# Two-layer degree-normalised graph convolution with residuals and row normalisation

A Trainium2 kernel in raw Bass, and a series of changes to it. Each change is traced through the code, then its result is given.

The kernel computes two graph-convolution layers over 8192 nodes, held as 16 blocks of 512. `Plan` fixes at build time the order of the tile loads, of the takes that PE makes from them, and of the entries that act, dve and gpsimd run. Lower and near tiles are taken for layer 0 while the row degrees are still being formed; far tiles are at first only summed for the degree, and are taken for layer 0 in sweep 2 together with layer 1, which sweep 3 completes. sp loads tiles into reused slots, PE multiplies them into six PSUM banks, dve flushes and normalises, act sums far tiles, makes high parts and empties banks, and gpsimd takes powers and moves rows. Semaphore counts computed from the plan order everything, and the partial sums of rows 0 to 8 lie in feature blocks of `feat0` that are not yet written, from which they are spilled to DRAM.

## The inputs

The reference program's inputs, by name, type and shape:

~~~text
x: float32 [8192, 128]
adj: float32 [8192, 8192]
L0_gnn_W: float32 [128, 128]
L0_gnn_b: float32 [128]
L1_gnn_W: float32 [128, 128]
L1_gnn_b: float32 [128]
~~~

## The kernel

This version passes the check below. Parts that the changes do not touch are left out, as marked.

~~~python
from contextlib import ExitStack
import concourse.bass as bass
from concourse import mybir
P = 128
N = 8192
T = 512
Q = T // P
NB = N // T
TILE = Q * T
HALF = TILE // 2
HQ = Q // 2
NEAR = [3] * 12 + [2, 2, 2, 6]
FAR_PARTS = 4
OWN_SLOTS = 3
H_SLOTS, LENT1_SLOTS = 4, 14
SHORT_HELD = (5, 9, 10, 11, 12, 13)
LENT3_SLOTS = 6
RING = 4
MORE = 2
AHEAD = {1: 0, 2: 1, 3: 1}
BANKS = 6
W = P + 1
SPILLED, NAT_AT = 9, 7
NAT_BYTES = 16384
PANEL_TAIL = 3
FOLDED, SCALED, NEAR_EVERY, FLUSH_LAG = 2.0, 4.0, 1.2, 0.6
SPLIT_LAG = 2
SPLIT_EARLY = 3
PREPARE = 4
LASTING = 15
TURN_EVERY, TURN1_LAG, FEATURES1_LAG = 2, 3, 1
ROWS3 = [r for k in range(NB // 2) for r in (NB - 1 - k, k)]
ALU = mybir.AluOpType
ACT = mybir.ActivationFunctionType
AX = mybir.AxisListType
F32 = mybir.dt.float32
F32R = mybir.dt.float32r
def held(j):
    return min(j, NEAR[j])
def early(i, j):
    return i + held(j) >= j
def far_columns(i):
    return [j for j in range(i, NB) if not early(i, j)]
def far_width(i):
    return T * len(far_columns(i))
def far_pieces(i, t):
    width, out = far_width(i), []
    for q in range(Q):
        first, last = max(q * width, t * TILE), min((q + 1) * width, (t + 1) * TILE)
        if first < last:
            out.append((q, t - q * width // TILE, first - t * TILE, last - t * TILE))
    return out
def phase(r):
    near = [(1, r, j) for j in range(r, NB) if early(r, j)]
    far = [(0, r, t) for t in range(far_width(r) // T)]
    panel = [(1, i, r - 1) for i in range(r, NB)] if r else []
    half = len(far) // 2
    row = far[:half] + near + far[half:]
    if not panel:
        return row
    kept = min(PANEL_TAIL, len(panel) - 1)
    middle = panel[:len(panel) - kept]
    spread = sorted([((k + 0.5) / len(row), 1, e) for k, e in enumerate(row)] +
                    [((k + 0.5) / len(middle) if k else 0.3 / len(row), 0, e) for k, e in enumerate(middle)])
    return [e for _, _, e in spread] + panel[len(panel) - kept:]
def up(i):
    return NB - 1 - i
class Plan:
    def __init__(self):
        self.loads, self.row_end, self.phase_start = [], [], []
        for r in range(NB):
            self.phase_start.append(len(self.loads))
            self.loads += phase(r)
            needed = [n for n, (sweep, i, j) in enumerate(self.loads) if i == r]
            self.row_end.append(max(needed))
        self.loads += [(2, i, j) for i in reversed(range(NB - 1)) for j in reversed(range(i + 1, NB))]
        self.loads += [(3, i, j) for i in ROWS3 for j in reversed(range(i + 1))]
        number = {key: n for n, key in enumerate(self.loads)}
        self.takes, self.pe_before, self.degree_at = [], {}, []
        ready = [end + SCALED for end in self.row_end]
        steps = []
        for j in range(NB):
            steps.append((self.row_end[j] + FOLDED, 0, "row", j, j))
            for k in range(held(j) + 1):
                steps.append((ready[j] + NEAR_EVERY * k, 1, "near", j - k, j))
            for i in range(j + 1, NB):
                steps.append((max(number[(1, i, j)] + 0.5, ready[j]), 2, "panel", i, j))
        needs, order = [], []
        reached = 0
        for place, _, kind, i, j in sorted(steps):
            reached = max(reached, place)
            if kind == "row":
                self.pe_before.setdefault(len(self.takes), []).extend([("features0", j), ("degree", j)])
                self.degree_at.append(len(self.takes))
                continue
            needs.append(min(-int(-reached // 1), NB * NB - 1))
            order.append(reached)
            self.takes.append((number[(1, i, j)], i, j, (0,)))
        self.natives = len(self.takes)
        for sweep, i, j in self.loads[NB * NB:]:
            n = number[(sweep, i, j)]
            needs.append(max(n, needs[-1]))
            order.append(max(n, order[-1]))
            self.takes.append((n, i, j, (0, 1) if sweep == 2 and not early(i, j) else (1,)))
        self.end = len(self.takes)
        self.needs = needs
        self.row_takes = {i: [u for u in range(self.natives) if self.takes[u][1] == i] for i in range(NB)}
        self.left_takes = {i: [u for u in self.row_takes[i] if self.takes[u][2] < i] for i in range(NB)}
        for i in range(SPILLED):
            assert max(self.takes[u][2] for u in self.row_takes[i]) < i + NAT_AT
        self.group = []
        first, self.last = {}, {}
        for u, (n, i, j, layers) in enumerate(self.takes):
            of = {}
            for layer in layers:
                if u >= self.natives:
                    kind = "late0" if layer == 0 else ("right1" if j > i else "left1")
                    g = of[layer] = (kind, i)
                    first.setdefault(g, u)
                    self.last[g] = u
            self.group.append(of)
        self.first = first
        feature_needed = {}
        for u, (_, i, j, layers) in enumerate(self.takes):
            if 1 in layers:
                feature_needed.setdefault(j, u)
        self.late_rows = [i for i in reversed(range(NB)) if ("late0", i) in first]
        self.turn0, self.turn1, self.features1 = {}, {}, {}
        before = -TURN_EVERY
        for i in reversed(range(NB)):
            end = self.last[("late0", i)] if i in self.late_rows else self.row_takes[i][-1]
            need = feature_needed[i]
            before = self.turn0[i] = min(max(end + 2, before + TURN_EVERY), need)
            self.turn1[i] = min(before + TURN1_LAG, need)
            self.features1[i] = min(self.turn1[i] + FEATURES1_LAG, need)
        self.empty = {g: u + 1 for g, u in self.last.items()}
        self.turn_out = {}
        for m, i in enumerate(ROWS3):
            g = ("left1", i)
            if m >= 2:
                self.empty[g] = max(self.empty[g], self.turn_out[ROWS3[m - 2]])
            self.turn_out[i] = self.empty[g] + 1
            if m >= 1:
                self.turn_out[i] = max(self.turn_out[i], self.turn_out[ROWS3[m - 1]] + 2)
        for table, kind in ((self.turn0, "turn0"), (self.turn1, "turn1"), (self.features1, "features1")):
            for i in reversed(range(NB)):
                if kind != "turn0" or i in self.late_rows:
                    self.pe_before.setdefault(min(table[i], self.end), []).append((kind, i))
        for i in ROWS3:
            self.pe_before.setdefault(min(self.turn_out[i], self.end), []).append(("turn_out", i))
        self.bank, self.bank_turn = {}, {}
        ends, used = [-1] * BANKS, [0] * BANKS
        for g in sorted(first, key=lambda g: first[g]):
            b = min(range(BANKS), key=lambda b: ends[b])
            assert ends[b] <= first[g], (g, ends)
            self.bank[g], self.bank_turn[g] = b, used[b]
            ends[b] = self.empty[g]
            used[b] += 1
        self.visits_before = [max(v for v in range(2 * self.natives) if v % BANKS == b) + 1 for b in range(BANKS)]
        lo_order = []
        for u, (n, i, j, layers) in enumerate(self.takes):
            key = (order[u] + (FLUSH_LAG if u < self.natives else SPLIT_LAG), 0.3)
            lo_order.append(max(key, lo_order[-1] if lo_order else key))
        self.take_of = {n: u for u, (n, _, _, _) in enumerate(self.takes)}
        last_late0 = max(self.last[g] for g in self.last if g[0] == "late0")
        self.lent_again = last_late0
        holds = [None] * (OWN_SLOTS + LENT1_SLOTS + LENT3_SLOTS)
        self.slot, self.held_before = [], []
        for n, (sweep, i, j) in enumerate(self.loads):
            usable = list(range(OWN_SLOTS))
            if sweep < 2:
                usable += range(OWN_SLOTS, OWN_SLOTS + LENT1_SLOTS)
            if sweep == 3:
                usable += range(OWN_SLOTS + LENT1_SLOTS, OWN_SLOTS + LENT1_SLOTS + LENT3_SLOTS)
            def free_at(s):
                m = holds[s]
                if m is None:
                    return -1 if s < OWN_SLOTS + LENT1_SLOTS else needs[last_late0]
                if m not in self.take_of:
                    return m
                return needs[self.take_of[m]]
            def short(s):
                return s < OWN_SLOTS or s - OWN_SLOTS in SHORT_HELD
            fit = [s for s in usable if free_at(s) < n]
            assert fit, (n, self.loads[n], [free_at(s) for s in usable])
            lasting = sweep == 1 and j >= i and j >= LASTING
            s = min(fit, key=lambda s: (lasting and short(s), free_at(s), s))
            self.slot.append(s)
            self.held_before.append(holds[s])
            holds[s] = n
        def last_on(slots):
            return max([u for u in range(self.natives) if self.slot[self.takes[u][0]] - OWN_SLOTS in slots])
        self.feature_clear = {}
        for i in range(NB):
            over = [H_SLOTS + (o - NAT_BYTES) // (TILE * 4) for o in (i * T * 4, NB * T * 4 + i * T * 4) if o >= NAT_BYTES]
            self.feature_clear[i] = 2 * last_on(over) + 2 if over else 0
        first_use = {0: 2 * last_on(range(LENT1_SLOTS - 4, LENT1_SLOTS)) + 1, 2: 2 * last_on([0]) + 1,
                     3: 2 * last_late0 + 1}
        self.buffer, self.half_before, where = [], [], {}
        for u, (n, _, _, _) in enumerate(self.takes):
            sweep = self.loads[n][0]
            ring = [(0, b) for b in range(RING)] + ([(sweep, b) for b in range(MORE)] if sweep == 3 or u <= last_late0 else [])
            for half in range(2):
                if u < self.natives:
                    self.buffer.append(None)
                    self.half_before.append(None)
                    continue
                b = min(ring, key=lambda b: where.get(b, first_use[b[0]]))
                self.buffer.append(b)
                self.half_before.append(where.get(b, first_use[b[0]]))
                where[b] = 2 * u + half
        self.landings, seen = [], [0] * len(holds)
        self.summed, self.far_summed, total, far_total = [], [], 0, 0
        for n, (sweep, i, j) in enumerate(self.loads):
            seen[self.slot[n]] += 1
            self.landings.append(seen[self.slot[n]])
            first_of_more = sweep == 1 and j == i < NB - 1
            total += sweep == 1 and j >= i and not first_of_more
            far_total += sweep == 0
            self.summed.append(total + first_of_more)
            self.far_summed.append(far_total)
        inf = float("inf")
        def ahead(k, sub):
            return k + AHEAD[self.loads[self.takes[k][0]][0]] if sub and k < self.end else k
        def hi_key(k, sub):
            k = ahead(k, sub)
            return (order[k], 0.25, k, sub) if k < self.end else (inf, 0, k, sub)
        def lo_key(k, sub):
            k = ahead(k, sub)
            return (*lo_order[k], k, sub) if k < self.end else (inf, 0, k, sub)
        act, dve, pool = [], [], []
        for u in range(self.natives):
            dve.append((lo_key(u, 0), "flush", u))
        for u in range(self.natives, self.end):
            act.append((hi_key(u, 0) + (0,), "high", u))
            dve.append((lo_key(u, 0) + (0,), "low", u))
        for n in range(NB * NB):
            sweep, i, j = self.loads[n]
            if sweep == 0:
                act.append(((n, 0, 0, 0), "far", n))
            elif j >= i:
                dve.append(((n, 0, 0, 0), "sum", n))
        split_at = {}
        for u, (n, i, j, layers) in enumerate(self.takes):
            if u >= self.natives and 0 in layers:
                split_at.setdefault(j, max(u - SPLIT_EARLY, self.natives))
        self.splits = sorted(split_at, key=lambda j: split_at[j])
        for m, j in enumerate(self.splits):
            act.append((hi_key(split_at[j], 0) + (m + 1,), "split_high", j))
            dve.append((lo_key(split_at[j], 0) + (m + 1,), "split_low", j))
        for i in range(NB):
            row = self.row_end[i]
            dve.append(((row + 0.6, 0, 0, 0), "fold", i))
            dve.append(((row + FOLDED + 0.1, 0, 0, 0), "take_degree", i))
            pool.append(((self.degree_at[i], 0, 0), "root", i))
            dve.append(((row + SCALED - 0.8, 0, 0, 0), "make_scale", i))
            dve.append(((row + SCALED - 0.8, 1, 0, 0), "features0", i))
            if i < SPILLED:
                pool.append(((self.row_takes[i][-1] + 1, 1, 0), "store_nat", i))
        for g in self.last:
            k = self.empty[g]
            (act if g[0] in ("late0", "right1") else dve).append(
                ((hi_key if g[0] in ("late0", "right1") else lo_key)(k, 1), "empty_" + g[0], g[1]))
            if g[0] == "right1":
                pool.append(((k, 2, 0), "store_right1", g[1]))
        for i in reversed(range(NB)):
            k0, k1, k2 = self.turn0[i], self.turn1[i], self.features1[i]
            split = min(k0 + 1, k1)
            if i in self.late_rows:
                dve.append((lo_key(max(k0 - PREPARE, self.turn0[i + 1] + 1), 2), "prepare", i))
            dve.append((lo_key(k0, 3), "add_x", i))
            pool.append(((split, 4, 0), "rstd_x1", i))
            dve.append((lo_key(split, 5), "make_x1", i))
            act.append((hi_key(k1, 6), "x1_columns", i))
            act.append((hi_key(k2, 7), "features1_high", i))
            dve.append((lo_key(k2, 8), "features1_low", i))
            pool.append(((split, 5, 0), "store_x1", i))
            free = self.turn0[i + 2] if i + 2 < NB else self.degree_at[NB - 1]
            pool.append(((max(k0 - 5, free), 9, up(i)), "load_x", i))
        for m, i in enumerate(ROWS3):
            k = self.turn_out[i]
            dve.append((lo_key(k, 3), "add_x1", i))
            pool.append(((k + 1, 4, 0), "rstd_out", i))
            dve.append((lo_key(k + 1, 5), "make_shift", i))
            act.append((hi_key(k + 2, 5), "make_out", i))
            pool.append(((k + 2, 5, 0), "store_out", i))
            free = self.turn_out[ROWS3[m - 2]] if m >= 2 else self.features1[0]
            pool.append(((max(self.empty[("left1", i)] - 6, free), 9, m), "load_x1", i))
        self.act = [e[1:] for e in sorted(act)]
        self.dve = [e[1:] for e in sorted(dve)]
        self.pool = [e[1:] for e in sorted(pool)]
    def nth(self, engine, kinds):
        return {(kind, i): m for m, (kind, i) in enumerate(e for e in engine if e[0] in kinds)}
def gnn_kernel(
    nc: bass.Bass,
    x_rows: bass.AP,
    x_cols: bass.AP,
    adj_tiles: bass.AP,
    adj_far: bass.AP,
    w0: bass.AP,
# ... lines 301 to 307 left out
):
    plan = Plan()
    loads, takes, end = plan.loads, plan.takes, plan.end
    SLOTS = OWN_SLOTS + LENT1_SLOTS + LENT3_SLOTS
    with ExitStack() as ctx:
        def sem(name):
            return ctx.enter_context(nc.semaphore(name))
        top = [-(-nc.sbuf_base // 64) * 64]
        def at(offset, name, shape, dtype=F32):
            return nc.alloc_sbuf_tensor_at(name, shape, dtype, offset=offset)
        def take_bytes(nbytes):
            offset = top[0]
            top[0] += -(-nbytes // 64) * 64
            return offset
        def put(name, shape, dtype=F32):
            nbytes = 4
            for d in shape[1:]:
                nbytes *= d
            return at(take_bytes(nbytes), name, shape, dtype)
# ... lines 327 to 336 left out
        low_ring = {0: at(ring_at + RING * HALF * 4, "low0", [P, RING, HALF], F32R)}
        own = put("own", [P, OWN_SLOTS, TILE])
        lent1_h = at(high0_at, "lent1_h", [P, H_SLOTS, TILE])
        lent1 = at(feat1_at + NAT_BYTES, "lent1", [P, LENT1_SLOTS - H_SLOTS, TILE])
        lent3 = at(feat0_at, "lent3", [P, LENT3_SLOTS, TILE])
        offset = feat0_at + LENT3_SLOTS * TILE * 4
        high_ring[2] = at(high0_at, "high2", [P, MORE, HALF], F32R)
        low_ring[2] = at(feat0_at, "low2", [P, MORE, HALF], F32R)
# ... lines 345 to 349 left out
        scratch = take_bytes(8 * T * 4 + 64)
        run = at(scratch, "run", [P, TILE])
        rowsum = at(scratch + 16 * T, "rowsum", [P, T])
        x_t = at(scratch + 20 * T, "x_t", [P, 2, T])
# ... lines 354 to 383 left out
        def raw(n):
            s = plan.slot[n]
            if s < OWN_SLOTS:
                return own[:, s, :]
            s -= OWN_SLOTS
            if s < LENT1_SLOTS:
                return lent1_h[:, s, :] if s < H_SLOTS else lent1[:, s - H_SLOTS, :]
            return lent3[:, s - LENT1_SLOTS, :]
        def nat(i):
            if i < SPILLED:
                return feat0[:, (i + NAT_AT) * Q:(i + NAT_AT + 1) * Q, :]
            return nat_last[:, (i - SPILLED) * Q:(i - SPILLED + 1) * Q, :]
        def high(m):
            ring, b = plan.buffer[m]
            return high_ring[ring][:, b, :]
        def low(m):
            ring, b = plan.buffer[m]
            return low_ring[ring][:, b, :]
        acc = [ctx.enter_context(nc.psum_tensor(f"acc{b}", [P, T], F32)) for b in range(BANKS)]
        turned = ctx.enter_context(nc.psum_tensor("turned", [P, T], F32))
        mixed = ctx.enter_context(nc.psum_tensor("mixed", [P, T], F32))
# ... lines 405 to 433 left out
        visit_flushed = sem("visit_flushed")
        nat_stored = sem("nat_stored")
        prepared = sem("prepared")
        turn0_done = sem("turn0_done")
# ... lines 438 to 456 left out
        stage_at = plan.nth(plan.act, ("empty_right1",))
        late = {i: m for m, i in enumerate(plan.late_rows)}
        third = {i: m for m, i in enumerate(ROWS3)}
        def ring_of_x(i):
            r = up(i) % 2
            loaded = sum(16 * (2 if k < SPILLED else 1) for k in range(i, NB) if up(k) % 2 == r)
            return r, loaded
        def ring_of_x1(i):
            r = third[i] % 2
            before = ring_of_x(0 if up(0) % 2 == r else 1)[1]
            loaded = sum(16 * (2 if k != NB - 1 else 1) for k in ROWS3[:third[i] + 1] if third[k] % 2 == r)
            return r, before + loaded
        block = ctx.enter_context(nc.Block())
        @block.sync
        def _(sp):
            sp.dma_start(w_sb[:, :], w0).then_inc(const_landed, 16)
            sp.dma_start(b_sb[:, :], b0.partition_broadcast(P)).then_inc(const_landed, 16)
            for n, (sweep, i, j) in enumerate(loads):
                if n in plan.phase_start:
                    k = plan.phase_start.index(n)
                    if k >= 2:
                        sp.wait_ge(mixed0_done, k - 1)
                    sp.dma_start(x_t[:, k % 2, :], x_cols[:, k * T:(k + 1) * T]).then_inc(x_t_landed[k % 2], 16)
                m = plan.held_before[n]
                if m is not None:
                    if loads[m][0] == 0:
                        sp.wait_ge(far_summed, plan.far_summed[m])
# ... lines 484 to 487 left out
                    else:
                        sp.wait_ge(low_ready, 2 * (plan.take_of[m] - plan.natives) + 2)
                elif plan.slot[n] >= OWN_SLOTS + LENT1_SLOTS:
                    sp.wait_ge(halves_used, 2 * plan.lent_again + 2)
                source = adj_far[plan.far_summed[n] - 1] if sweep == 0 else adj_tiles[i, j]
                sp.dma_start(raw(n), source).then_inc(tile_landed[plan.slot[n]], 16)
        @block.gpsimd
        def _(pool):
# ... lines 496 to 499 left out
            pool.wait_ge(ident_ready, 1)
            nc.gpsimd.tensor_copy(ident_r[:, :], ident[:, :]).then_inc(ident_ready, 1)
            nc.gpsimd.memset(half[:, :, :], 0.5).then_inc(powers_ready, 1)
            nc.gpsimd.memset(minus_half[:, :], -0.5).then_inc(powers_ready, 1)
            pool.wait_ge(powers_ready, 2)
            def stored(i):
                m = stage_at[("empty_right1", i)]
                pool.wait_ge(sums_stored[m % 2], 16 * (m // 2 + 1))
            for kind, i in plan.pool:
                if kind == "store_right1":
                    m = stage_at[("empty_right1", i)]
                    pool.wait_ge(staged, m + 1)
                    pool.dma_start(sums_rows[i], stage[:, m % 2, :]).then_inc(sums_stored[m % 2], 16)
                elif kind == "store_nat":
                    pool.wait_ge(visit_flushed, 2 * plan.row_takes[i][-1] + 2)
                    if i > 0:
                        pool.wait_ge(nat_stored, 16 * i)
                    pool.dma_start(nat_rows[i], nat(i)).then_inc(nat_stored, 16)
                elif kind == "root":
                    pool.wait_ge(deg_ready, i + 1)
                    nc.gpsimd.tensor_tensor(root[:, :, :], deg[:, :, :], half[:, :, :], ALU.pow).then_inc(root_ready, 1)
                elif kind in ("rstd_x1", "rstd_out"):
                    pool.wait_ge(var_ready, norm[({"rstd_x1": "make_x1", "rstd_out": "make_shift"}[kind], i)] + 1)
                    nc.gpsimd.tensor_tensor(rstd[:, :], var[:, :], minus_half[:, :], ALU.pow).then_inc(rstd_ready, 1)
                elif kind == "load_x":
                    r, _ = ring_of_x(i)
                    if i >= NB - 2:
                        pool.wait_ge(scale_ready, NB)
                        if i == NB - 1:
                            pool.dma_start(w_sb[:, :], w1).then_inc(const1_landed, 16)
                            pool.dma_start(b_sb[:, :], b1.partition_broadcast(P)).then_inc(const1_landed, 16)
                    else:
                        pool.wait_ge(h_ready, up(i) - 1)
                    pool.dma_start(x_in[:, r], x_rows[i]).then_inc(x_landed[r], 16)
                    if i < SPILLED:
                        pool.wait_ge(nat_stored, 16 * SPILLED)
                        pool.dma_start(nat_in[:, r], nat_rows[i]).then_inc(x_landed[r], 16)
                elif kind == "store_x1":
# ... lines 538 to 559 left out
        def _(pe):
            for u in range(end + 1):
                for kind, i in plan.pe_before.get(u, []):
                    if kind == "features0":
# ... lines 564 to 572 left out
                    elif kind == "degree":
# ... lines 574 to 579 left out
                        mm.then_inc(degree_done, 1)
                    elif kind == "turn0":
                        pe.wait_ge(h_ready, up(i))
                        pe.wait_ge(sums0_ready, late[i] + 1)
                        for q in range(Q):
                            mm = nc.tensor.transpose(turned_q[:, q, :], late_t[:, q * P:(q + 1) * P], ident[:, :])
# ... lines 586 to 596 left out
                    elif kind == "features1":
# ... lines 598 to 603 left out
                        mm.then_inc(mixed1_done, 1)
                    elif kind == "turn_out":
                        if third[i] == 0:
                            pe.wait_ge(h_ready, NB)
# ... lines 608 to 613 left out
                        mm.then_inc(turn_out_done, 1)
                if u == end:
                    break
                n, i, j, layers = takes[u]
                if u < plan.natives:
                    pe.wait_ge(feat0_ready, j + 1)
# ... lines 620 to 632 left out
                for layer in layers:
# ... lines 634 to 639 left out
                    if layer == 0:
                        pe.wait_ge(split_ready, plan.splits.index(j) + 1)
                    else:
                        pe.wait_ge(feat1_ready, up(j) + 1)
                for half in range(2):
                    a_high, a_low = high(2 * u + half), low(2 * u + half)
                    pe.wait_ge(low_ready, 2 * (u - plan.natives) + half + 1)
                    if half == 1 and u == plan.last.get(("left1", i)):
                        bank = acc[plan.bank[("left1", i)]]
# ... lines 649 to 666 left out
        def _(act):
            for kind, i in plan.act:
# ... lines 669 to 688 left out
                elif kind == "split_high":
                    if i == plan.splits[0]:
                        act.wait_ge(halves_used, 2 * plan.natives)
                        act.wait_ge(tile_summed, plan.summed[-1])
                        act.wait_ge(far_summed, plan.far_summed[-1])
# ... lines 694 to 704 left out
                elif kind == "empty_late0":
# ... lines 706 to 710 left out
                    else:
                        act.wait_ge(turn0_done, late[i])
                    nc.scalar.copy(late_t[:, :], acc[b][:, :]).then_inc(bank_emptied[b], 1)
                    act.wait_ge(bank_emptied[b], plan.bank_turn[g] + 1)
                    act.sem_inc(sums0_ready, 1)
                elif kind == "make_out":
# ... lines 717 to 720 left out
                    else:
                        for r in range(2):
                            act.wait_ge(sums_stored[r], 16 * len([k for k in stage_at.values() if k % 2 == r]))
                    for q in range(Q):
                        ins = nc.scalar.activation(o[:, m % 2, q, :], h[:, q, :], ACT.Identity, bias=shift[:, q:q + 1],
# ... lines 726 to 739 left out
        def _(dve):
            taken = [0]
            def then(ins):
                taken[0] += 1
                ins.then_inc(dve_step, 1)
                dve.wait_ge(dve_step, taken[0])
# ... lines 746 to 750 left out
            def moments_of_h():
                for q in range(Q):
                    ins = nc.vector.bn_stats(stats[:, q, :], h[:, q, :])
                then(ins)
                for q in range(Q):
                    ins = nc.vector.bn_aggr(moments[:, q, :], stats[:, q, :])
                then(ins)
                nc.vector.tensor_scalar(var[:, :], moments[:, :, 1], 1e-5, None, ALU.add).then_inc(var_ready, 1)
            def normalise(m, dst, done):
                dve.wait_ge(rstd_ready, m + 1)
                for q in range(Q):
                    ins = nc.vector.tensor_scalar(dst[:, q, :], h[:, q, :], moments[:, q, 0:1], rstd[:, q:q + 1],
                                                  ALU.subtract, ALU.mult)
                ins.then_inc(done, 1)
            held_back = []
            for kind, i in plan.dve:
                if kind == "low":
                    n = takes[i][0]
                    for half in range(2):
                        m = 2 * i + half
                        dve.wait_ge(high_ready, m - 2 * plan.natives + 1)
                        nc.vector.tensor_tensor(low(m), raw(n)[:, half * HALF:(half + 1) * HALF],
                                                high(m).bitcast(F32), ALU.subtract).then_inc(low_ready, 1)
                elif kind == "sum":
                    held_back.append(i)
# ... lines 776 to 801 left out
                elif kind == "flush":
                    _, r, j, _ = takes[i]
                    before = [u for u in plan.row_takes[r] if u < i]
                    for half in range(2):
# ... lines 806 to 809 left out
                        if before:
                            dve.wait_ge(visit_flushed, 2 * before[-1] + half + 1)
                            ins = nc.vector.tensor_tensor(part, part, summed, ALU.add)
                        else:
# ... lines 814 to 838 left out
                elif kind == "features0":
                    dve.wait_ge(scale_ready, i + 1)
                    if i >= NAT_AT:
                        dve.wait_ge(nat_stored, 16 * (i - NAT_AT + 1))
                    nc.vector.memset(feat0[:, i * Q:(i + 1) * Q, P:W], 1.0)
                    for q in range(Q):
                        ins = nc.vector.tensor_scalar(feat0[:, i * Q + q, :P], biased[:, q, :],
                                                      scale[:, i, 0, q:q + 1], None, ALU.mult)
                    ins.then_inc(feat0_ready, 1)
                elif kind == "split_low":
                    k = plan.splits.index(i)
                    dve.wait_ge(split_high_ready, k + 1)
                    rows = slice(i * Q, (i + 1) * Q)
# ... lines 852 to 864 left out
                elif kind == "add_x":
                    r, loaded = ring_of_x(i)
                    if i in late:
                        dve.wait_ge(turn0_done, late[i] + 1)
                        dve.wait_ge(prepared, late[i] + 1)
                    else:
                        dve.wait_ge(x_landed[r], loaded)
# ... lines 872 to 874 left out
                    for q in range(Q):
                        ins = nc.vector.scalar_tensor_tensor(
                            out=h[:, q, :], in0=turned_q[:, q, :] if i in late else nat(i)[:, q, :P],
                            scalar=scale[:, i, 0, q:q + 1], in1=x_in[:, r, q, :], op0=ALU.mult, op1=ALU.add)
                    ins.then_inc(h_ready, 1)
# ... lines 880 to 907 left out
                elif kind == "add_x1":
# ... lines 909 to 922 left out
                    nc.vector.scalar_tensor_tensor(out=h[:, :, :], in0=z[:, :, :], scalar=0.0,
                                                   in1=x_in[:, r], op0=ALU.max, op1=ALU.add).then_inc(z_ready, 1)
                    dve.wait_ge(z_ready, 2 * m + 2)
                    moments_of_h()
                elif kind == "make_shift":
                    dve.wait_ge(rstd_ready, norm[(kind, i)] + 1)
                    if third[i] >= 1:
                        dve.wait_ge(out_ready, third[i])
                    nc.vector.scalar_tensor_tensor(out=shift[:, :], in0=moments[:, :, 0], scalar=-1.0, in1=rstd[:, :],
                                                   op0=ALU.mult, op1=ALU.mult).then_inc(shift_ready, 1)
def kernel(x, adj, L0_gnn_W, L0_gnn_b, L1_gnn_W, L1_gnn_b):
    import numpy as _np
    import concourse.bacc as _bacc
    from concourse.bass_utils import run_bass_kernel_spmd as _run
    arrays = {
        "x_rows": _np.ascontiguousarray(_np.asarray(x).reshape(NB, Q, P, P).transpose(0, 2, 1, 3)),
        "x_cols": _np.ascontiguousarray(_np.asarray(x).T),
        "adj_tiles": _np.ascontiguousarray(
            _np.asarray(adj).reshape(NB, T, NB, Q, P).transpose(0, 2, 4, 3, 1)).reshape(NB, NB, P, TILE),
        "adj_far": _np.concatenate([
            _np.concatenate([_np.asarray(adj)[i * T:(i + 1) * T, j * T:(j + 1) * T] for j in far_columns(i)], axis=1)
            .reshape(Q, P, far_width(i)).transpose(1, 0, 2).reshape(P, -1, TILE).transpose(1, 0, 2)
            for i in range(NB) if far_width(i)]),
        "w0": _np.ascontiguousarray(L0_gnn_W),
        "b0": _np.ascontiguousarray(L0_gnn_b),
        "w1": _np.ascontiguousarray(L1_gnn_W),
        "b1": _np.ascontiguousarray(L1_gnn_b),
    }
    nc = _bacc.Bacc("TRN2", target_bir_lowering=False, num_devices=1, dynamic_dma_scratch_size=8192)
    args = [nc.dram_tensor(name, a.shape, F32, kind="ExternalInput").ap() for name, a in arrays.items()]
    args.append(nc.dram_tensor("out_rows", (NB, P, Q, P), F32, kind="ExternalOutput").ap())
    args.append(nc.dram_tensor("x1_rows", (NB, P, Q, P), F32, kind="Internal").ap())
    args.append(nc.dram_tensor("sums_rows", (NB, P, T), F32, kind="Internal").ap())
    args.append(nc.dram_tensor("nat_rows", (SPILLED, P, Q, W), F32, kind="Internal").ap())
    gnn_kernel(nc, *args)
    r = _run(nc, [arrays], core_ids=[0])
    got = r.results[0]["out_rows"]
    return _np.ascontiguousarray(got.transpose(0, 2, 1, 3)).reshape(N, P)
~~~

## The check

Each version is built for the chip and then run in the instruction-level simulator with its race detector on. The run must end, and the outputs must be finite and agree with the reference within bounds. A version can fail by a data race (a PSUM bank conflict among them), a semaphore race, a deadlock, NaN or inf, wrong values, a read of memory that it has not written, or a refusal by the build. The simulator fills memory that was never written with NaN and refuses most reads of bytes that still belong to an earlier tile.

## Change 1, to the kernel above

This one passes the check and is taken as given; some later changes start from it.

~~~diff
--- before.py
+++ after.py
@@ -9,7 +9,7 @@
 TILE = Q * T
 HALF = TILE // 2
 HQ = Q // 2
-NEAR = [3] * 12 + [2, 2, 2, 6]
+NEAR = [3] * NB
 FAR_PARTS = 4
 OWN_SLOTS = 3
 H_SLOTS, LENT1_SLOTS = 4, 14
@@ -17,7 +17,7 @@
 LENT3_SLOTS = 6
 RING = 4
 MORE = 2
-AHEAD = {1: 0, 2: 1, 3: 1}
+AHEAD = {1: 0, 2: 0, 3: 1}
 BANKS = 6
 W = P + 1
 SPILLED, NAT_AT = 9, 7
@@ -39,10 +39,8 @@
     return min(j, NEAR[j])
 def early(i, j):
     return i + held(j) >= j
-def far_columns(i):
-    return [j for j in range(i, NB) if not early(i, j)]
 def far_width(i):
-    return T * len(far_columns(i))
+    return T * len([j for j in range(i, NB) if not early(i, j)])
 def far_pieces(i, t):
     width, out = far_width(i), []
     for q in range(Q):
@@ -183,7 +181,7 @@
                 return s < OWN_SLOTS or s - OWN_SLOTS in SHORT_HELD
             fit = [s for s in usable if free_at(s) < n]
             assert fit, (n, self.loads[n], [free_at(s) for s in usable])
-            lasting = sweep == 1 and j >= i and j >= LASTING
+            lasting = sweep == 1 and j >= i
             s = min(fit, key=lambda s: (lasting and short(s), free_at(s), s))
             self.slot.append(s)
             self.held_before.append(holds[s])
@@ -232,22 +230,19 @@
         for u in range(self.natives):
             dve.append((lo_key(u, 0), "flush", u))
         for u in range(self.natives, self.end):
-            act.append((hi_key(u, 0) + (0,), "high", u))
-            dve.append((lo_key(u, 0) + (0,), "low", u))
+            act.append((hi_key(u, 0), "high", u))
+            dve.append((lo_key(u, 0), "low", u))
         for n in range(NB * NB):
             sweep, i, j = self.loads[n]
             if sweep == 0:
                 act.append(((n, 0, 0, 0), "far", n))
             elif j >= i:
                 dve.append(((n, 0, 0, 0), "sum", n))
-        split_at = {}
-        for u, (n, i, j, layers) in enumerate(self.takes):
-            if u >= self.natives and 0 in layers:
-                split_at.setdefault(j, max(u - SPLIT_EARLY, self.natives))
-        self.splits = sorted(split_at, key=lambda j: split_at[j])
-        for m, j in enumerate(self.splits):
-            act.append((hi_key(split_at[j], 0) + (m + 1,), "split_high", j))
-            dve.append((lo_key(split_at[j], 0) + (m + 1,), "split_low", j))
+        self.splits = [j for j in reversed(range(NB)) if any(not early(i, j) for i in range(j))]
+        for j in self.splits:
+            at = number[(2, max(i for i in range(j) if not early(i, j)), NB - 1)] - 2
+            act.append(((at, 0.2, 0, 0), "split_high", j))
+            dve.append(((at + SPLIT_LAG, 0.31, 0, 0), "split_low", j))
         for i in range(NB):
             row = self.row_end[i]
             dve.append(((row + 0.6, 0, 0, 0), "fold", i))
@@ -940,9 +935,8 @@
         "adj_tiles": _np.ascontiguousarray(
             _np.asarray(adj).reshape(NB, T, NB, Q, P).transpose(0, 2, 4, 3, 1)).reshape(NB, NB, P, TILE),
         "adj_far": _np.concatenate([
-            _np.concatenate([_np.asarray(adj)[i * T:(i + 1) * T, j * T:(j + 1) * T] for j in far_columns(i)], axis=1)
-            .reshape(Q, P, far_width(i)).transpose(1, 0, 2).reshape(P, -1, TILE).transpose(1, 0, 2)
-            for i in range(NB) if far_width(i)]),
+            _np.asarray(adj)[i * T:(i + 1) * T, N - far_width(i):].reshape(Q, P, far_width(i)).transpose(1, 0, 2)
+            .reshape(P, -1, TILE).transpose(1, 0, 2) for i in range(NB) if far_width(i)]),
         "w0": _np.ascontiguousarray(L0_gnn_W),
         "b0": _np.ascontiguousarray(L0_gnn_b),
         "w1": _np.ascontiguousarray(L1_gnn_W),
~~~

## Change 2, to the kernel above

~~~diff
--- before.py
+++ after.py
@@ -130,7 +130,8 @@
         for i in reversed(range(NB)):
             end = self.last[("late0", i)] if i in self.late_rows else self.row_takes[i][-1]
             need = feature_needed[i]
-            before = self.turn0[i] = min(max(end + 2, before + TURN_EVERY), need)
+            late = i in self.late_rows
+            before = self.turn0[i] = min(max(end + (2 if late else 1), before + TURN_EVERY), need)
             self.turn1[i] = min(before + TURN1_LAG, need)
             self.features1[i] = min(self.turn1[i] + FEATURES1_LAG, need)
         self.empty = {g: u + 1 for g, u in self.last.items()}
@@ -139,9 +140,9 @@
             g = ("left1", i)
             if m >= 2:
                 self.empty[g] = max(self.empty[g], self.turn_out[ROWS3[m - 2]])
-            self.turn_out[i] = self.empty[g] + 1
+            self.turn_out[i] = self.empty[g] + 4
             if m >= 1:
-                self.turn_out[i] = max(self.turn_out[i], self.turn_out[ROWS3[m - 1]] + 2)
+                self.turn_out[i] = max(self.turn_out[i], self.turn_out[ROWS3[m - 1]] + 3)
         for table, kind in ((self.turn0, "turn0"), (self.turn1, "turn1"), (self.features1, "features1")):
             for i in reversed(range(NB)):
                 if kind != "turn0" or i in self.late_rows:
@@ -214,7 +215,7 @@
         for n, (sweep, i, j) in enumerate(self.loads):
             seen[self.slot[n]] += 1
             self.landings.append(seen[self.slot[n]])
-            first_of_more = sweep == 1 and j == i < NB - 1
+            first_of_more = sweep == 1 and j == i and any(early(i, k) for k in range(i + 1, NB))
             total += sweep == 1 and j >= i and not first_of_more
             far_total += sweep == 0
             self.summed.append(total + first_of_more)
~~~

The change moves turn0 one take earlier for rows outside late_rows, moves turn_out later and spaces it wider, and rewrites the first_of_more test. Two things are to be checked: whether each row outside late_rows has its last flush into nat(i) before add_x reads it, and whether the later turn_out still lets every group find a bank of acc emptied by its first take.

Rows 0 to 11 have far blocks, so rows 12 to 15 lie outside `late_rows`. Native takes run to 177, and 171 to 174 are (15, 15), (14, 15), (13, 15), (12, 15), the last takes of those rows. `turn0` becomes 172, 174, 176 and 178. A flush is keyed lo_key(u, 0), `add_x` lo_key(turn0, 3), and `lo_order` never falls, so at least the whole flush of the next take stands between a row's last write of nat(i) and its reader. For these rows `add_x` itself also waits for `visit_flushed` to reach `2 * plan.row_takes[i][-1] + 2`, the count of that last flush, and this wait orders the read behind it.

Banks are given out from `first` and `empty`. With S the first take of sweep 3, the row at m = 2 empties at S + 32 while `turn_out` of m = 0 is S + 20; at m = 3 it is S + 34 against S + 23. Two successive rows fill 16 or 17 takes and `turn_out` trails `empty` by at most 6, so the max in `empty` never acts and `ends` keeps every value. `early(i, i + 1)` holds for i below 15, so `first_of_more` is unchanged too.

Verdict: it passes the check.

Result: the version passed the check.

## Change 3, on top of change 1

~~~diff
--- before.py
+++ after.py
@@ -9,7 +9,7 @@
 TILE = Q * T
 HALF = TILE // 2
 HQ = Q // 2
-NEAR = [3] * NB
+NEAR = [3] * 12 + [2, 2, 2, 6]
 FAR_PARTS = 4
 OWN_SLOTS = 3
 H_SLOTS, LENT1_SLOTS = 4, 14
@@ -25,7 +25,6 @@
 PANEL_TAIL = 3
 FOLDED, SCALED, NEAR_EVERY, FLUSH_LAG = 2.0, 4.0, 1.2, 0.6
 SPLIT_LAG = 2
-SPLIT_EARLY = 3
 PREPARE = 4
 LASTING = 15
 TURN_EVERY, TURN1_LAG, FEATURES1_LAG = 2, 3, 1
@@ -181,7 +180,7 @@
                 return s < OWN_SLOTS or s - OWN_SLOTS in SHORT_HELD
             fit = [s for s in usable if free_at(s) < n]
             assert fit, (n, self.loads[n], [free_at(s) for s in usable])
-            lasting = sweep == 1 and j >= i
+            lasting = sweep == 1 and j >= i and j >= LASTING
             s = min(fit, key=lambda s: (lasting and short(s), free_at(s), s))
             self.slot.append(s)
             self.held_before.append(holds[s])
~~~

The change restores the uneven NEAR table and the LASTING test and drops the unused SPLIT_EARLY, keeping the tail-slice packing of adj_far and the load-number keys of the splits. Two things are to be checked: whether the last far_width(i) columns of each row are the columns that early leaves far, and whether plan.splits lists the blocks in the order in which act and dve split them.

Row 9 has `early(9, 12)` false, 9 + 2 being below 12, and `early(9, 15)` true, 9 + 6 reaching 15. Its far blocks are 12, 13, 14, but its last `far_width(9)` = 1536 columns are 13, 14, 15. Rows 10 and 11 are off likewise. Their degrees would come out wrong, yet outputs are compared only after a completed run.

`plan.splits` starts 15, 14, 13, 12. The greatest far row is 8 for 15 but 11, 10, 9 for 14, 13, 12, so `at` is 275 for 15 and 260, 264, 269 for the others. act therefore meets `split_high` of 14 first. Its high passes start at 266.2, so that split directly follows the last far entry. The wait for `2 * plan.natives` halves stands under `if i == plan.splits[0]`, which is block 15, three splits later.

nat(7) is `feat0` block 14, the block this split copies. dve's flushes still add row 7's sums there, and nothing orders act's early read against those writes: a data race, met before any value is compared.

Verdict: it fails with a data race.

Result: the version failed with a data race.

~~~text
RaceCondition: Single-core race (core 0)
WRITE(feat0_49) without proper synchronization with prior op READ(feat0_49) which is Activation instruction #103, but this WRITE is only synchronized with Activation instructions through #98.
Prior Instruction I-10863 : ACT TensorCopy out=[dt.float32r@feat0_high_52_set+7168:[[8192, 128], [1, 512]]] in=[dt.float32@feat0_49_set+7224:[[8256, 128], [129, 4], [1, 128]]]  update:S[split_high_ready]++1
Current Instruction I-13822 : DVE TensorTensor wait:S[visit_flushed]>=265 out=[dt.float32@feat0_49_set+7224:[[8256, 128], [1, 258]]] in=[dt.float32@feat0_49_set+7224:[[8256, 128], [1, 258]], dt.float32@acc4_set:[[512, 128], [1, 258]]] op=AluOpType.add  update:S[visit_flushed]++1
~~~

## Change 4, to the kernel above

~~~diff
--- before.py
+++ after.py
@@ -17,7 +17,7 @@
 LENT3_SLOTS = 6
 RING = 4
 MORE = 2
-AHEAD = {1: 0, 2: 1, 3: 1}
+AHEAD = {1: 0, 2: 0, 3: 1}
 BANKS = 6
 W = P + 1
 SPILLED, NAT_AT = 9, 7
@@ -39,10 +39,8 @@
     return min(j, NEAR[j])
 def early(i, j):
     return i + held(j) >= j
-def far_columns(i):
-    return [j for j in range(i, NB) if not early(i, j)]
 def far_width(i):
-    return T * len(far_columns(i))
+    return T * len([j for j in range(i, NB) if not early(i, j)])
 def far_pieces(i, t):
     width, out = far_width(i), []
     for q in range(Q):
@@ -940,9 +938,8 @@
         "adj_tiles": _np.ascontiguousarray(
             _np.asarray(adj).reshape(NB, T, NB, Q, P).transpose(0, 2, 4, 3, 1)).reshape(NB, NB, P, TILE),
         "adj_far": _np.concatenate([
-            _np.concatenate([_np.asarray(adj)[i * T:(i + 1) * T, j * T:(j + 1) * T] for j in far_columns(i)], axis=1)
-            .reshape(Q, P, far_width(i)).transpose(1, 0, 2).reshape(P, -1, TILE).transpose(1, 0, 2)
-            for i in range(NB) if far_width(i)]),
+            _np.asarray(adj)[i * T:(i + 1) * T, N - far_width(i):].reshape(Q, P, far_width(i)).transpose(1, 0, 2)
+            .reshape(P, -1, TILE).transpose(1, 0, 2) for i in range(NB) if far_width(i)]),
         "w0": _np.ascontiguousarray(L0_gnn_W),
         "b0": _np.ascontiguousarray(L0_gnn_b),
         "w1": _np.ascontiguousarray(L1_gnn_W),
~~~

The change removes far_columns, packs adj_far from the last far_width(i) columns of each row, and sets AHEAD for sweep 2 to 0. Two things are to be checked: whether the columns that early leaves far form the tail of every row under this NEAR, and whether the bank-emptying and turn steps, now placed one take sooner, leave act and dve free of a wait cycle.

Row 9 has `held(12)` = 2 and `held(15)` = 6, so `early(9, 12)` is false and `early(9, 15)` true. Its far blocks are 12, 13 and 14, and `far_width(9)` is 1536. `N - far_width(9):` packs 13, 14 and 15. Row 10 leaves 13 and 14 far but gets 14 and 15; row 11 leaves 14 and gets 15. Sweep 0 tiles enter no take and serve only the row sums, while (1, 9, 15) is near and is summed by dve as well. In these rows the degree counts block 15 twice and misses one far block, so `scale` is wrong.

With AHEAD 0 an emptying or turn entry at k follows the high or low pass of take k. It needs PE steps before take k, and these need only entries keyed at or below k, within a ring of three takes, or of two after `last_late0`. `split_at` for block 14 is 182, before take 185 wants it and before `empty_late0` of row 11 at 186. No cycle arises: the run ends, and rows of blocks 9 to 11 carry wrong values.

Verdict: it gives wrong values.

Result: the version gave wrong values.

~~~text
output 0 (8192, 128): relative error 2.270e-02 (under 2e-2 is asked for); farthest at (4621, 125): 2.1351699829101562 for 1.1551707983016968
~~~

## Change 5, on top of change 1

~~~diff
--- before.py
+++ after.py
@@ -22,12 +22,10 @@
 W = P + 1
 SPILLED, NAT_AT = 9, 7
 NAT_BYTES = 16384
-PANEL_TAIL = 3
-FOLDED, SCALED, NEAR_EVERY, FLUSH_LAG = 2.0, 4.0, 1.2, 0.6
+PANEL_TAIL = 4
+FOLDED, SCALED, NEAR_EVERY, FLUSH_LAG = 2.0, 4.0, 0.7, 0.6
 SPLIT_LAG = 2
-SPLIT_EARLY = 3
 PREPARE = 4
-LASTING = 15
 TURN_EVERY, TURN1_LAG, FEATURES1_LAG = 2, 3, 1
 ROWS3 = [r for k in range(NB // 2) for r in (NB - 1 - k, k)]
 ALU = mybir.AluOpType
~~~

The change raises PANEL_TAIL to 4, lowers NEAR_EVERY to 0.7 and deletes the unused constants SPLIT_EARLY and LASTING. Two things are to be checked: whether every load in the new order still finds a slot whose free_at lies before it, and whether the new take order keeps each flush and features0 on dve ahead of whatever pe and pool wait for from it.

Sweeps 0 and 1 may use 3 + 14 = 17 slots. A far tile is free at its own number, and a panel tile one load after it once its column has features. Four panel loads now follow `row_end[r]`, so in phases 1 to 11 `ready[r]` is the phase's last number, and column r's near tiles free 0, 1, 2 and 3 loads later. During phase r the plan holds at most 1 + 2 + 3 + 4 = 10 tiles of columns from r on, 4 of column r - 1 and 2 panel tiles: 16. The short last phases hold no more, and `needs` is capped at 255 for sweep 2.

`features0` of j is keyed row_end + 3.2; the first take of column j lies at row_end + 4 and its flush 0.6 later. `root` stands in pool's order at row_end + 2. A `store_nat` ahead of it waits for a flush keyed at most row_end + 2.6, ahead of `make_scale` at 3.2. Block 15 waits for nat(8), whose last flush, of (8, 11), is keyed 237.7 against 258.2.

Verdict: it passes the check.

Result: the version passed the check.

## Change 6, on top of change 5

~~~diff
--- before.py
+++ after.py
@@ -9,7 +9,7 @@
 TILE = Q * T
 HALF = TILE // 2
 HQ = Q // 2
-NEAR = [3] * NB
+NEAR = [3] * 12 + [2, 2, 2, 6]
 FAR_PARTS = 4
 OWN_SLOTS = 3
 H_SLOTS, LENT1_SLOTS = 4, 14
~~~

The change replaces the uniform NEAR by a table with 2 for columns 12 to 14 and 6 for column 15. Two things are to be checked: whether the last far_width(i) columns packed into adj_far are those that early leaves far in each row, and whether plan.splits, in descending column order, matches the order in which act and dve run the splits.

For row 9, 9 + `held(12)` = 11 leaves block 12 far and 9 + `held(15)` = 15 makes block 15 early. The far blocks are 12, 13, 14, while the packed tail holds 13, 14, 15. Rows 10 and 11 are shifted in the same way, so three blocks of degrees are wrong. That fault shows only in the finished output.

`plan.splits` begins with 15, whose greatest far row is now 8. Load (2, 8, 15) is number 277, so its split is keyed 275. Blocks 14, 13 and 12 have far rows 11, 10 and 9 and keys 260, 264 and 269. Native takes end at 259 + 6 * 0.7 = 263.2, where the high passes start, so act goes from its last far entry straight to `split_high` of 14. The waits on native work stand under `if i == plan.splits[0]`, true only for 15, the fourth split run.

Block 14 of `feat0` also holds nat(7), since NAT_AT is 7. The flushes of row 7 write it on dve, and act's copy of the block has no wait behind them. Read and write race, before any comparison.

Verdict: it fails with a data race.

Result: the version failed with a data race.

~~~text
RaceCondition: Single-core race (core 0)
READ(feat0_49) without proper synchronization with prior op WRITE(feat0_49) which is DVE instruction #510, but this READ is only synchronized with DVE instructions through #501.
Prior Instruction I-13813 : DVE TensorTensor wait:S[visit_flushed]>=263 out=[dt.float32@feat0_49_set+7224:[[8256, 128], [1, 258]]] in=[dt.float32@feat0_49_set+7224:[[8256, 128], [1, 258]], dt.float32@acc4_set:[[512, 128], [1, 258]]] op=AluOpType.add  update:S[visit_flushed]++1
Current Instruction I-10864 : ACT TensorCopy out=[dt.float32r@feat0_high_52_set+7168:[[8192, 128], [1, 512]]] in=[dt.float32@feat0_49_set+7224:[[8256, 128], [129, 4], [1, 128]]]  update:S[split_high_ready]++1
~~~

## Change 7, on top of change 5

~~~diff
--- before.py
+++ after.py
@@ -505,8 +505,6 @@
                     pool.dma_start(sums_rows[i], stage[:, m % 2, :]).then_inc(sums_stored[m % 2], 16)
                 elif kind == "store_nat":
                     pool.wait_ge(visit_flushed, 2 * plan.row_takes[i][-1] + 2)
-                    if i > 0:
-                        pool.wait_ge(nat_stored, 16 * i)
                     pool.dma_start(nat_rows[i], nat(i)).then_inc(nat_stored, 16)
                 elif kind == "root":
                     pool.wait_ge(deg_ready, i + 1)
~~~

The change removes the wait on nat_stored that let each store_nat begin only after the previous store had landed. Two things are to be checked: whether nat_stored reaching 16 * (i - NAT_AT + 1) still proves that the store from the bytes features0 overwrites has finished, and whether load_x reads nat_rows only after all SPILLED stores have landed.

`store_nat` issues `pool.dma_start(nat_rows[i], nat(i)).then_inc(nat_stored, 16)`, now held only by `visit_flushed`. nat(0) lies in `feat0` block 7, and `features0` of block 7 waits for `16 * (i - NAT_AT + 1)`, one store's worth, before it writes there. Rows 0, 1, 2 and 3 end with columns 3, 4, 5 and 6, all taken without block 7's features; row 4 is the first that needs column 7. So four stores can be under way together when dve makes this wait.

The Trainium skill's DMA page says that each of the 16 engines posts its own +1, and that with two DMAs in flight on one semaphore a wait can pass before the earlier has landed. The sixteen increments can be a mixture of the four stores, with part of nat(0) still unread when dve overwrites it. The count no longer stands for one store.

`load_x` waits for 16 * SPILLED = 144, everything the nine stores give, so that place holds. The wait in `features0` is a semaphore race.

Verdict: it fails with a semaphore race.

Result: the version failed with a semaphore race.

~~~text
SemaphoreRace: DVE (I-13435) waits for semaphore $158 nat_stored >= 16, which can be met by Pool (I-1210) (incremented it to 16) and also by Pool (I-1222) (incremented it to 64): on hardware the wait may pass after either.
~~~

## Change 8, to the kernel above

This one passes the check and is taken as given; a later change starts from it.

~~~diff
--- before.py
+++ after.py
@@ -232,8 +232,8 @@
         for u in range(self.natives):
             dve.append((lo_key(u, 0), "flush", u))
         for u in range(self.natives, self.end):
-            act.append((hi_key(u, 0) + (0,), "high", u))
-            dve.append((lo_key(u, 0) + (0,), "low", u))
+            act.append((hi_key(u, 0), "high", u))
+            dve.append((lo_key(u, 0), "low", u))
         for n in range(NB * NB):
             sweep, i, j = self.loads[n]
             if sweep == 0:
~~~

## Change 9, on top of change 1

~~~diff
--- before.py
+++ after.py
@@ -9,7 +9,7 @@
 TILE = Q * T
 HALF = TILE // 2
 HQ = Q // 2
-NEAR = [3] * NB
+NEAR = [3] * 12 + [2, 2, 2, 6]
 FAR_PARTS = 4
 OWN_SLOTS = 3
 H_SLOTS, LENT1_SLOTS = 4, 14
@@ -25,7 +25,6 @@
 PANEL_TAIL = 3
 FOLDED, SCALED, NEAR_EVERY, FLUSH_LAG = 2.0, 4.0, 1.2, 0.6
 SPLIT_LAG = 2
-SPLIT_EARLY = 3
 PREPARE = 4
 LASTING = 15
 TURN_EVERY, TURN1_LAG, FEATURES1_LAG = 2, 3, 1
@@ -181,7 +180,7 @@
                 return s < OWN_SLOTS or s - OWN_SLOTS in SHORT_HELD
             fit = [s for s in usable if free_at(s) < n]
             assert fit, (n, self.loads[n], [free_at(s) for s in usable])
-            lasting = sweep == 1 and j >= i
+            lasting = sweep == 1 and j >= i and j >= LASTING
             s = min(fit, key=lambda s: (lasting and short(s), free_at(s), s))
             self.slot.append(s)
             self.held_before.append(holds[s])
@@ -238,11 +237,12 @@
                 act.append(((n, 0, 0, 0), "far", n))
             elif j >= i:
                 dve.append(((n, 0, 0, 0), "sum", n))
-        self.splits = [j for j in reversed(range(NB)) if any(not early(i, j) for i in range(j))]
-        for j in self.splits:
-            at = number[(2, max(i for i in range(j) if not early(i, j)), NB - 1)] - 2
-            act.append(((at, 0.2, 0, 0), "split_high", j))
-            dve.append(((at + SPLIT_LAG, 0.31, 0, 0), "split_low", j))
+        split_at = {j: number[(2, max(i for i in range(j) if not early(i, j)), NB - 1)] - 2
+                    for j in reversed(range(NB)) if any(not early(i, j) for i in range(j))}
+        self.splits = sorted(split_at, key=lambda j: split_at[j])
+        for j, at in split_at.items():
+            act.append(((at, 0.2, self.splits.index(j), 0), "split_high", j))
+            dve.append(((at + SPLIT_LAG, 0.31, self.splits.index(j), 0), "split_low", j))
         for i in range(NB):
             row = self.row_end[i]
             dve.append(((row + 0.6, 0, 0, 0), "fold", i))
~~~

The change restores the uneven NEAR and the LASTING test, and sorts plan.splits by their load-number position, keeping the tail-slice adj_far. Two things are to be checked: whether the last far_width(i) columns of each row are its far columns, and whether split_low on dve comes late enough that the native flushes behind it are not needed for halves_used to reach 2 * plan.natives.

Row 9's far blocks are 12, 13 and 14, because `early(9, 15)` holds with `held(15)` = 6, but its packed tail is 13, 14, 15; rows 10 and 11 are off too. That would spoil degrees, but only a run that ends is compared.

`plan.splits` now starts with 14, far row 11, at 260. act holds `split_high` of 14 until all 178 native takes are used. `split_low` of 14 sits on dve at (262, 0.31) and waits for it. Takes 171 to 177 are column 15's near takes, placed from 259 in steps of 1.2, so the flushes of 174 to 177 have keys 263.2 and more, behind that split.

`turn0[15]` is 171 + 2 = 173 and `turn1[15]` 176, so before take 176 PE turns the x1 of block 15. `make_x1` of 15 is keyed lo_key(174, 5), at 263.2, also behind the split. PE waits for dve's x1, dve for act's split, and act for takes 176 and 177. Take 177 would also want the bank of take 174 flushed, but PE stops earlier.

Verdict: it deadlocks.

Result: the version deadlocked.

~~~text
DeadlockException: Deadlock detected!
simulate(): machine quiescent with 14 timeline(s) still parked — deadlock:
  Core 0: DVE waits for ACT, ACT waits for PE, PE waits for DVE.
  Core 0: DVE is stuck at I-14213 (TensorTensor, kernel.py:847): split_high_ready (Sem143) is 0 and must be >= 1. ACT I-10866 (TensorCopy, kernel.py:689) would add 1, but comes 1 instruction after I-10865, where ACT is stuck; 11 more instructions would add to it.
  Core 0: ACT is stuck at I-10865 (EventSemaphore, just before kernel.py:689): halves_used (Sem140) is 352 and must be >= 356. PE I-5286 (Matmult, kernel.py:624) would add 1, but comes 12 instructions after I-5272, where PE is stuck; 515 more instructions would add to it.
[cut]
~~~

## Change 10, on top of change 8

~~~diff
--- before.py
+++ after.py
@@ -17,7 +17,7 @@
 LENT3_SLOTS = 6
 RING = 4
 MORE = 2
-AHEAD = {1: 0, 2: 1, 3: 1}
+AHEAD = {1: 0, 2: 0, 3: 1}
 BANKS = 6
 W = P + 1
 SPILLED, NAT_AT = 9, 7
@@ -25,7 +25,6 @@
 PANEL_TAIL = 3
 FOLDED, SCALED, NEAR_EVERY, FLUSH_LAG = 2.0, 4.0, 1.2, 0.6
 SPLIT_LAG = 2
-SPLIT_EARLY = 3
 PREPARE = 4
 LASTING = 15
 TURN_EVERY, TURN1_LAG, FEATURES1_LAG = 2, 3, 1
@@ -240,14 +239,13 @@
                 act.append(((n, 0, 0, 0), "far", n))
             elif j >= i:
                 dve.append(((n, 0, 0, 0), "sum", n))
-        split_at = {}
-        for u, (n, i, j, layers) in enumerate(self.takes):
-            if u >= self.natives and 0 in layers:
-                split_at.setdefault(j, max(u - SPLIT_EARLY, self.natives))
+        natives_end = order[self.natives - 1] + FLUSH_LAG
+        split_at = {j: max(number[(2, max(i for i in range(j) if not early(i, j)), NB - 1)] - 2, natives_end)
+                    for j in reversed(range(NB)) if any(not early(i, j) for i in range(j))}
         self.splits = sorted(split_at, key=lambda j: split_at[j])
-        for m, j in enumerate(self.splits):
-            act.append((hi_key(split_at[j], 0) + (m + 1,), "split_high", j))
-            dve.append((lo_key(split_at[j], 0) + (m + 1,), "split_low", j))
+        for j, at in split_at.items():
+            act.append(((at, 0.2, self.splits.index(j), 0), "split_high", j))
+            dve.append(((at + SPLIT_LAG, 0.31, self.splits.index(j), 0), "split_low", j))
         for i in range(NB):
             row = self.row_end[i]
             dve.append(((row + 0.6, 0, 0, 0), "fold", i))
@@ -940,9 +938,8 @@
         "adj_tiles": _np.ascontiguousarray(
             _np.asarray(adj).reshape(NB, T, NB, Q, P).transpose(0, 2, 4, 3, 1)).reshape(NB, NB, P, TILE),
         "adj_far": _np.concatenate([
-            _np.concatenate([_np.asarray(adj)[i * T:(i + 1) * T, j * T:(j + 1) * T] for j in far_columns(i)], axis=1)
-            .reshape(Q, P, far_width(i)).transpose(1, 0, 2).reshape(P, -1, TILE).transpose(1, 0, 2)
-            for i in range(NB) if far_width(i)]),
+            _np.asarray(adj)[i * T:(i + 1) * T, N - far_width(i):].reshape(Q, P, far_width(i)).transpose(1, 0, 2)
+            .reshape(P, -1, TILE).transpose(1, 0, 2) for i in range(NB) if far_width(i)]),
         "w0": _np.ascontiguousarray(L0_gnn_W),
         "b0": _np.ascontiguousarray(L0_gnn_b),
         "w1": _np.ascontiguousarray(L1_gnn_W),
~~~

The change keys the splits by load number, no earlier than natives_end, packs adj_far from each row's last columns, and sets AHEAD for sweep 2 to 0. Two things are to be checked: whether those last columns are the far ones under this NEAR, and whether each split_high and split_low comes before the high and low rings fill behind the take waiting on split_ready.

Row 9 leaves blocks 12, 13 and 14 far, since `early(9, 15)` holds, and gets 13, 14, 15; rows 10 and 11 are shifted too. Those degrees would be wrong, but values are compared only after a run that ends.

The last native take lies at 259 + 6 * 1.2 = 266.2, so `natives_end` is 266.8. `plan.splits` starts with 14, whose own place 260 is raised to 266.8: `split_high` at (266.8, 0.2), `split_low` at (268.8, 0.31). Takes 178 to 188 all have order 266.2, so their high passes at 266.2 and low passes at 268.2 precede both. Take 185, (11, 14), is the first with layer 0 and the last of ("late0", 11). With AHEAD 0, `empty_late0` of row 11, keyed at 186, stands on act between the high passes of 186 and 187.

PE at take 185 waits for `split_ready`, raised behind dve's low passes. dve stands at the low pass of 187 and wants its high pass. act stands before that at `empty_late0`, which copies the bank take 185 completes. The circle is closed.

Verdict: it deadlocks.

Result: the version deadlocked.

~~~text
DeadlockException: Deadlock detected!
simulate(): machine quiescent with 7 timeline(s) still parked — deadlock:
  Core 0: ACT waits for PE, PE waits for DVE, DVE waits for ACT.
  Core 0: ACT is stuck at I-10956 (EventSemaphore, just before kernel.py:711): halves_used (Sem140) is 370 and must be >= 372. PE I-5479 (Matmult, kernel.py:661) would add 1, but comes 12 instructions after I-5467, where PE is stuck; 497 more instructions would add to it.
  Core 0: PE is stuck at I-5467 (EventSemaphore, just before kernel.py:659): split_ready (Sem152) is 0 and must be >= 1. DVE I-14422 (TensorTensor, kernel.py:850) would add 1, but comes 28 instructions after I-14382, where DVE is stuck; 11 more instructions would add to it.
[cut]
~~~
